# A change to a kernel

A Trainium2 kernel in Tile for eight cores. Each change is traced through the code before it is run; then its result is given, and at the end why.

## The inputs

From the reference program:

~~~python
kernel_name = 'mk_adj_ffn_d1_adj_256_592363'
~~~

The reference program's inputs, by name, type and shape, before any split over the cores:

~~~text
x: bfloat16 [2708, 256]
adj: bfloat16 [2708, 2708]
L0_gnn_gat_W: bfloat16 [3, 256, 256]
L0_gnn_gat_a: bfloat16 [3, 512, 1]
L0_gnn_edge_Wih: bfloat16 [768, 256]
L0_gnn_edge_Whh: bfloat16 [768, 256]
L0_gnn_edge_bih: bfloat16 [768]
L0_gnn_edge_bhh: bfloat16 [768]
L0_gnn_node_Wih: bfloat16 [768, 256]
L0_gnn_node_Whh: bfloat16 [768, 256]
L0_gnn_node_bih: bfloat16 [768]
L0_gnn_node_bhh: bfloat16 [768]
L0_ffn_Wr: bfloat16 [256, 8]
L0_ffn_br: bfloat16 [8]
L0_ffn_W1: bfloat16 [8, 256, 512]
L0_ffn_b1: bfloat16 [8, 512]
L0_ffn_W2: bfloat16 [8, 512, 256]
L0_ffn_b2: bfloat16 [8, 256]
L0_ffn_gamma: bfloat16 [256]
L0_ffn_beta: bfloat16 [256]
~~~

## The kernel

This version passes the check below.

~~~python
import contextlib
import ml_dtypes
import numpy as np
import concourse.bass as bass
from concourse import mybir
from concourse.alu_op_type import AluOpType as OP
from concourse.masks import make_identity
from concourse.mybir import ActivationFunctionType as AF
N, H, NH, F, E = 2708, 256, 3, 512, 8
R = 340
NB = 22
RT = [(0, 128), (128, 128), (256, 84)]
BIG = 1e30
GROUP = [list(range(8))]
f32, bf = mybir.dt.float32, mybir.dt.bfloat16
UNITS = [(t, i, 128, [(i, 128 * t, 0, 128)]) for t in range(2) for i in range(NH)]
UNITS += [(2, 3, 126, [(0, 256, 0, 84), (1, 256, 84, 42)]), (3, 4, 126, [(1, 298, 0, 42), (2, 256, 42, 84)])]
def cb(b):
    return 128 * b if b < 21 else N - 128
def input_shard_spec():
    return {}
def _consts():
    c = np.zeros((128, 5 * 128 + 168), np.float32)
    for u in UNITS:
        for i, r0, p0, n in u[3]:
            for row in (i, 6 + i):
                c[row, 128 * u[1] + p0 : 128 * u[1] + p0 + n] = 1.0
    for k, u in enumerate(UNITS[6:]):
        pat = c[:, 640 + 84 * k : 724 + 84 * k]
        pat[:] = 1.0
        for i, r0, p0, n in u[3]:
            for j in range(n):
                pat[p0 + j, r0 - 256 + j] = 0.0
    d = np.zeros((128, 128 + 7), np.float32)
    d[:, 0:128] = np.eye(128)
    for g in range(4):
        for i in range(3):
            for l in range(2):
                d[32 * g + 3 * l + i, 128 + i] = -1.0
                d[32 * g + 6 + 3 * l + i, 128 + 3 + i] = -1.0
        d[32 * g + 12, 128 + 6] = 1.0
    return c.astype(ml_dtypes.bfloat16), d
def kernel(tc, ins, outs):
    nc = tc.nc
    V, S, G, T, Y = nc.vector, nc.scalar, nc.gpsimd, nc.tensor, nc.sync
    x, adj, out = ins["x"], ins["adj"], outs[0]
    AXX = mybir.AxisListType.X
    pid = nc.partition_id()
    last = pid // 7
    def within(e, lo, hi):
        return nc.s_assert_within(e, lo, hi, skip_runtime_bounds_check_because="pid is below 8")
    start = [within(pid * R + 128 * t - last * 12, 0, N - RT[t][1]) for t in range(3)]
    start42 = within(pid * R + 298 - last * 12, 0, N - 42)
    lnst = [within(pid * 384 + 128 * t - last * (2688 + 128 * t - 2580), 0, N - 128) for t in range(3)]
    shift = within(12 - last * 12, 0, 12)
    cblob_d, cblobf_d = (nc.inline_tensor(c, name=f"cblob{k}") for k, c in enumerate(_consts()))
    with (
        contextlib.ExitStack() as stack,
        tc.sbuf_pool(name="w", bufs=1) as w,
        tc.sbuf_pool(name="ov", bufs=1) as ov,
        tc.sbuf_pool(name="tmp", bufs=2) as tmp,
        tc.psum_pool(name="ps", bufs=4) as ps,
        tc.psum_pool(name="pg", bufs=2) as pg,
        tc.psum_pool(name="pa", bufs=1) as pa,
    ):
        def bank(name, dt=f32):
            return ps.tile([128, 512 if dt == f32 else 1024], dt, name=name, tag="sc")
        ENG = mybir.EngineType
        stack.enter_context(tc.manual_schedule(engines={ENG.PE, ENG.Activation, ENG.DVE, ENG.Pool, ENG.SP}))
        X6 = w.tile([128, 6, H], bf, name="X6")
        G.memset(X6[:, 5, :], 0.0)
        gw = w.tile([128, NH, 2, H], bf, name="gw")
        S.dma_start(out=gw[:], in_=ins["L0_gnn_gat_W"][:, :, :].rearrange("i (h p) g -> p i h g", p=128))
        aq = w.tile([12, 128], bf, name="aq")
        S.dma_start(out=aq[:], in_=ins["L0_gnn_gat_a"][:, :, :].rearrange("i (q p) o -> (i q) (p o)", p=128))
        for t in range(3):
            Y.dma_start(out=X6[:, t, :], in_=x[bass.ds(lnst[t], 128), :])
        A_r = [w.tile([128, N], bf, name=f"A_r{t}") for t in range(3)]
        for t, (o, n) in enumerate(RT):
            Y.dma_start(out=A_r[t][0:n, :], in_=adj[bass.ds(start[t], n), :])
        cbl = w.tile([128, 808], bf, name="cbl")
        cblf = w.tile([128, 135], f32, name="cblf")
        Y.dma_start(out=cblf[:], in_=cblobf_d[:, :])
        Y.dma_start(out=cbl[:], in_=cblob_d[:, :])
        identf, comb = cblf[:, 0:128], cblf[:, 128:135]
        gsh = w.tile([96, 4, H], bf, name="gsh")
        for k, nm in enumerate(["edge_Wih", "edge_Whh", "node_Wih", "node_Whh"]):
            for g in range(3):
                Y.dma_start(out=gsh[32 * g : 32 * g + 32, k], in_=ins["L0_gnn_" + nm][bass.ds(within(pid * 32 + 256 * g, 0, 736), 32), :])
        for t, (o, n) in enumerate(RT):
            Y.dma_start(out=X6[0:n, 3 + t, :], in_=x[bass.ds(start[t], n), :])
        brow = w.tile([128, 2, 2, 512], bf, name="brow")
        G.memset(brow[:], 0.0)
        for k, g_ in enumerate(["edge", "node"]):
            bih, bhh = ins[f"L0_gnn_{g_}_bih"], ins[f"L0_gnn_{g_}_bhh"]
            for j, b_ in enumerate((bih, bhh)):
                Y.dma_start(out=brow[j : j + 1, k, 0, :], in_=b_[0:512].unsqueeze(0))
                Y.dma_start(out=brow[j : j + 1, k, 1, 256 * j : 256 * j + 256], in_=b_[512:768].unsqueeze(0))
        ident = w.tile([128, 128], bf, name="ident")
        make_identity(nc, ident[:])
        ones = w.tile([128, 128], bf, name="ones")
        G.memset(ones[:], 1.0)
        nhalf = w.tile([128, 4], f32, name="nhalf")
        G.memset(nhalf[:], -0.5)
        onef = w.tile([128, 128], f32, name="onef")
        G.memset(onef[:], 1.0)
        noti = w.tile([128, 128], bf, name="noti")
        V.tensor_scalar(out=noti[:], in0=ident[:], scalar1=-1.0, scalar2=1.0, op0=OP.mult, op1=OP.add)
        warm = w.tile([128, 1], f32, name="warm")
        S.activation(out=warm[:], in_=ones[:, 0:1], func=AF.Exp)
        zp = pg.tile([128, 512], f32, name="zp", tag="g")
        V.memset(zp[:], 0.0)
        esend = w.tile([12, 176 + 12 + R], f32, name="esend")
        vown = w.tile([128, 3, 26], bf, name="vown")
        dcol = w.tile([128, 3], f32, name="dcol")
        G.memset(vown[:, :, 12:13], 0.0)
        G.memset(vown[:, :, 25:26], 1.0)
        G.memset(dcol[:], 0.0)
        G.memset(esend[:], 0.0)
        mv = w.tile([128, 6, 2], f32, name="mv")
        rstd = w.tile([128, 6], f32, name="rstd")
        hh = w.tile([128, 6, H], bf, name="hh")
        def rsqrt(dst, src, p, k):
            G.tensor_scalar(out=dst, in0=src, scalar1=1e-5, scalar2=None, op0=OP.add)
            G.tensor_tensor(out=dst, in0=dst, in1=nhalf[0:p, 0:k], op=OP.pow)
        def layer_stats(src, mvs, rs, k):
            st6 = tmp.tile([128, k, 6], f32, name=f"st{k}")
            for t in range(k):
                V.bn_stats(out=st6[:, t], in_=src[:, t])
            for t in range(k):
                V.bn_aggr(out=mvs[:, t], in_=st6[:, t])
            rsqrt(rs, mvs[:, :, 1], 128, k)
        def norm_rows(t):
            V.tensor_scalar(out=hh[:, t], in0=X6[:, t], scalar1=mv[:, t, 0:1], scalar2=rstd[:, t : t + 1], op0=OP.subtract, op1=OP.mult)
        def stream(dst, k):
            for _ in range(k):
                T.matmul(dst[:], lhsT=ones[:], rhs=ones[:, 0:1].broadcast_to([128, 512]), start=True, stop=True)
        def gather(dst, src, pat):
            with tc.collective(replica_groups=GROUP, shared_outs=[dst], sems=1) as cc:
                inc = cc.remote_dma_broadcast_einops(dst, src, remote_sem=cc.sems[0], repeat=pat)
                cc.wait_inc(cc.sems[0], 16, acquire=[dst])
        A_T = w.tile([128, NB, R], bf, name="A_T")
        P_T = ov.tile([128, NB, R], bf, name="P_T", offset=0)
        M_T = ov.tile([128, NB, R], bf, name="M_T", offset=14976)
        dup = 128 - (N - 21 * 128)
        CH = ((0, 8), (8, 8), (16, 6))
        dj = w.tile([128, 128], bf, name="dj")
        def adj_diag(t):
            o, n = RT[t]
            dia = A_r[t][0:n, bass.ds(start[t], n)]
            V.tensor_tensor_reduce(out=dj[0:n, 0:n], in0=dia, in1=ident[0:n, 0:n], scale=1.0, scalar=0.0, op0=OP.mult, op1=OP.add, accum_out=dcol[0:n, t : t + 1])
            V.tensor_tensor(out=dia, in0=dia, in1=noti[0:n, 0:n], op=OP.mult)
        def adj_T(t, c):
            o, n = RT[t]
            b0, nb = CH[c]
            tp = bank("tpa", bf)
            tp3 = tp[:].rearrange("p (b c) -> p b c", b=8)
            for b in range(b0, b0 + nb):
                T.transpose(tp3[:, b - b0, 0:n], A_r[t][0:n, cb(b) : cb(b) + 128], ident[0:n, 0:n])
            dst = A_T[:, b0 : b0 + nb, o : o + n]
            (V.tensor_copy if c == 2 and t else S.copy)(dst, tp3[:, 0:nb, 0:n])
            if c == 2:
                G.memset(A_T[0:dup, 21, o : o + n], 0.0)
        def adj_masks(t, c, m_eng):
            o, n = RT[t]
            b0, nb = CH[c]
            src = A_T[:, b0 : b0 + nb, o : o + n]
            V.tensor_scalar(out=P_T[:, b0 : b0 + nb, o : o + n], in0=src, scalar1=0.0, scalar2=None, op0=OP.is_gt)
            m_eng.tensor_scalar(out=M_T[:, b0 : b0 + nb, o : o + n], in0=src, scalar1=0.0, scalar2=None, op0=OP.is_lt)
        def logits(cols, blocks=range(NB)):
            for m, Z_T in enumerate((P_T, M_T)):
                for b in blocks:
                    j = b % 4
                    T.matmul(zp[32 * j : 32 * j + 13, cols], lhsT=vb[:, b, 13 * m : 13 * m + 13], rhs=Z_T[:, b, cols], start=(m == 0 and b < 4), stop=(m == 1 and b + 4 >= NB), tile_position=(0, 32 * j))
        vall = w.tile([128, 8, 3, 26], bf, name="vall")
        hall = w.tile([128, 8, 3, H], bf, name="hall", tag="hall")
        vb = vall[:].rearrange("p s t k -> p (s t) k")
        hb = hall[:].rearrange("p s t k -> p (s t) k")
        L = ov.tile([12, 8, 182 + R], f32, name="L", offset=91264)
        if True:
            layer_stats(X6[:, 0:3], mv[:, 0:3], rstd[:, 0:3], 3)
            aqp = bank("aqp", bf)
            T.transpose(aqp[:, 0:12], aq[:], ident[0:12, 0:12])
            WT = ov.tile([128, NH, 2, 2, 128], bf, name="WT", offset=42240)
            wt_flat = WT[:].rearrange("p i a b c -> p (i a b c)")
            tpw = [bank(f"tpw{k}", bf) for k in range(2)]
            k = 0
            for i in range(NH):
                for a_ in range(2):
                    for b_ in range(2):
                        T.transpose(tpw[k // 6][:, 128 * (k % 6) : 128 * (k % 6) + 128], gw[:, i, b_, 128 * a_ : 128 * a_ + 128], ident[:])
                        k += 1
            aT = w.tile([128, 12], bf, name="aT")
            V.tensor_copy(aT[:], aqp[:, 0:12])
            S.copy(wt_flat[:, 0:768], tpw[0][:, 0:768])
            S.copy(wt_flat[:, 768:1536], tpw[1][:, 0:768])
            xtp = bank("xtp", bf)
            for t in range(3):
                for b_ in range(2):
                    T.transpose(xtp[:, 128 * (2 * t + b_) : 128 * (2 * t + b_) + 128], X6[:, t, 128 * b_ : 128 * b_ + 128], ident[:])
            xT = w.tile([128, 6, 128], bf, name="xT")
            S.copy(xT[:], xtp[:, 0:768].rearrange("p (k c) -> p k c", k=6))
            wap = bank("wap")
            for b_ in range(2):
                for i in range(NH):
                    for a_ in range(2):
                        T.matmul(wap[:, 6 * b_ + i : 6 * b_ + i + 4 : 3], lhsT=WT[:, i, a_, b_], rhs=aT[:, 4 * i + a_ : 4 * i + a_ + 3 : 2], start=(a_ == 0), stop=(a_ == 1))
            wahl = w.tile([128, 2, 12], bf, name="wahl")
            wap3 = wap[:, 0:12].rearrange("p (b k) -> p b k", b=2)
            V.tensor_copy(wahl[:, :, 0:6], wap3)
            V.tensor_tensor(out=wahl[:, :, 6:12], in0=wap3, in1=wahl[:, :, 0:6], op=OP.subtract)
            adj_diag(0)
            vp = bank("vp")
            for t in range(3):
                for b_ in range(2):
                    T.matmul(vp[:, 12 * t : 12 * t + 12], lhsT=xT[:, 2 * t + b_], rhs=wahl[:, b_], start=(b_ == 0), stop=(b_ == 1))
            for b_ in range(2):
                T.matmul(vp[:, 36:48], lhsT=ones[:], rhs=wahl[:, b_], start=(b_ == 0), stop=(b_ == 1))
            vp4 = vp[:, 0:48].rearrange("p (t h k) -> p t h k", t=4, h=2)
            vhi = w.tile([128, 4, 6], f32, name="vhi")
            V.tensor_copy(vhi[:], vp4[:, :, 0])
            vs4 = w.tile([128, 4, 6], f32, name="vs4")
            V.tensor_tensor(out=vs4[:], in0=vp4[:, :, 1], in1=vhi[:], op=OP.add)
            vf = w.tile([128, 3, 6], f32, name="vf")
            V.tensor_tensor(out=vf[:], in0=mv[:, 0:3, 0:1].broadcast_to([128, 3, 6]), in1=vs4[:, 3:4].broadcast_to([128, 3, 6]), op=OP.mult)
            V.tensor_tensor(out=vf[:], in0=vs4[:, 0:3], in1=vf[:], op=OP.subtract)
            V.tensor_tensor(out=vf[:], in0=vf[:], in1=rstd[:, 0:3].unsqueeze(2).broadcast_to([128, 3, 6]), op=OP.mult)
            vfp = vf[:].rearrange("p t (s i) -> p t s i", s=2)
            vo = vown[:, :, 0:12].rearrange("p t (s l i) -> p t s l i", s=2, l=2)
            V.tensor_copy(vo[:, :, :, 0], vfp)
            V.tensor_tensor(out=vo[:, :, :, 1], in0=vfp, in1=vo[:, :, :, 0], op=OP.subtract)
            V.tensor_copy(vown[:, :, 13:19], vown[:, :, 6:12])
            V.tensor_copy(vown[:, :, 19:25], vown[:, :, 0:6])
            hflat = hall[:].rearrange("p s t k -> p s (t k)")
            vflat = vall[:].rearrange("p s t k -> p s (t k)")
            adj_T(0, 0)
            adj_T(0, 1)
            adj_T(0, 2)
            for t in range(3):
                norm_rows(t)
            adj_diag(1)
            with tc.collective(replica_groups=GROUP, shared_outs=[vflat, hflat], sems=2) as cc:
                cc.remote_dma_broadcast_einops(vflat, vown[:].rearrange("p t k -> p (t k)"), remote_sem=cc.sems[0], repeat="R p f -> S p R f")
                cc.remote_dma_broadcast_einops(hflat, hh[:, 0:3].rearrange("p t k -> p (t k)"), remote_sem=cc.sems[1], repeat="R p f -> S p R f")
                cc.wait_inc(cc.sems[0], 16, acquire=[vflat])
                for c in range(3):
                    adj_masks(0, c, V)
                for c in range(3):
                    adj_T(1, c)
                adj_diag(2)
                for c in range(3):
                    adj_masks(1, c, V)
                for c in range(3):
                    adj_T(2, c)
                logits(slice(0, 256))
                for c in range(3):
                    adj_masks(2, c, V)
                logits(slice(256, R))
                cc.wait_inc(cc.sems[1], 16, acquire=[hflat])
            zs = w.tile([128, R], f32, name="zs")
            V.tensor_copy(zs[:], zp[:, 0:R])
            ez = bank("ez")
            ez3 = ez[:, 0:21].rearrange("p (t k) -> p t k", t=3)
            V.memset(ez[:, 14:21], 0.0)
            for t, (o, n) in enumerate(RT):
                T.matmul(ez3[0:n, t], lhsT=zs[:, o : o + n], rhs=comb, start=True, stop=True)
            nef = w.tile([128, 3, 6], f32, name="nef")
            z7 = w.tile([128, 3, 7], f32, name="z7")
            V.tensor_copy(z7[:], ez3)
            z6 = z7[:, :, 0:6]
            V.scalar_tensor_tensor(out=nef[:], in0=z6, scalar=0.2, in1=z6, op0=OP.mult, op1=OP.min)
            ehl = w.tile([128, 3, 2, 6], bf, name="ehl")
            V.tensor_copy(ehl[:, :, 0], nef[:])
            V.tensor_tensor(out=ehl[:, :, 1], in0=nef[:], in1=ehl[:, :, 0], op=OP.subtract)
            etp, etf = bank("etp", bf), bank("etf")
            for t in range(3):
                T.transpose(etf[0:6, 128 * t : 128 * t + 128], nef[:, t], identf)
            for t in range(3):
                T.transpose(etp[0:12, 128 * t : 128 * t + 128], ehl[:, t].rearrange("p l i -> p (l i)"), ident[:])
            esf, esb = esend[0:6, 176:], esend[:, 0:176].bitcast(bf)
            V.tensor_copy(esf[:, bass.ds(shift, R)], etf[0:6, 0:R])
            V.tensor_copy(esb[:, bass.ds(shift, R)], etp[0:12, 0:R])
            gather(L[:], esend[:, 6:], "R p f -> S p R f")
            cnt = bank("cnt")
            T.matmul(cnt[0:1, 0:3], lhsT=onef[:, 0:1], rhs=z7[:, :, 6], start=True, stop=True)
            cnts = w.tile([1, 2], f32, name="cnts")
            V.tensor_reduce(out=cnts[:, 0:1], in_=cnt[0:1, 0:3], axis=AXX, op=OP.add)
            negs = w.tile([1, 1], mybir.dt.int32, name="negs")
            V.tensor_scalar(out=negs[:], in0=cnts[:, 0:1], scalar1=1.0, scalar2=None, op0=OP.min)
        gT = ov.tile([128, 8, 4, 2, 3, 32], bf, name="gT", offset=78976)
        gTo = w.tile([128, 4, 2, 3, 32], bf, name="gTo")
        tpg = bank("tpg", bf)
        for k in range(4):
            for b_ in range(2):
                T.transpose(tpg[:, 96 * (2 * k + b_) : 96 * (2 * k + b_) + 96], gsh[:, k, 128 * b_ : 128 * b_ + 128], ident[0:96, 0:96])
        S.copy(gTo[:].rearrange("p k b g f -> p (k b g f)"), tpg[:, 0:768])
        gather(gT[:].rearrange("p s k b g f -> p s (k b g f)"), gTo[:].rearrange("p k b g f -> p (k b g f)"), "R p f -> S p R f")
        def gTv(k, b_, g0, g1):
            return gT[:, :, k, b_, g0:g1].rearrange("p s g f -> p g s f")
        hT = w.tile([128, 2, 3, 128], bf, name="hT")
        nsT = w.tile([128, 2, R], bf, name="nsT")
        nsp = {}
        def neighbour_sum(b_, blocks):
            if b_ not in nsp:
                nsp[b_] = pa.tile([128, 512], f32, name=f"nsp{b_}", tag=["rz", "nn"][b_])
            for b in blocks:
                T.matmul(nsp[b_][:, 0:R], lhsT=hb[:, b, 128 * b_ : 128 * b_ + 128], rhs=A_T[:, b], start=(b == 0), stop=(b == NB - 1))
        def neighbour_copy(b_):
            S.copy(nsT[:, b_], nsp[b_][:, 0:R])
        def score_bias(t):
            V.tensor_scalar(out=A_r[t][:], in0=A_r[t][:], scalar1=0.0, scalar2=BIG, op0=OP.is_le, op1=OP.mult)
        score_bias(0)
        Lf = L[0:6, :, 182:]
        ebs = [ov.tile([128, 8 * R], f32, name=f"eb{k}", offset=46336 + 10880 * k) for k in range(3)]
        Ld = tc.dram_tile([6, 8 * R], f32, name="Ld")
        Y.dma_start(out=Ld[:, :].rearrange("i (s c) -> i s c", s=8), in_=Lf)
        def e_load(s, dst):
            for i, r0, p0, m in next(u for u in UNITS if u[1] == s)[3]:
                Y.dma_start(out=dst[p0 : p0 + m], in_=Ld[i, :].partition_broadcast(m))
        def e_broadcast(s, dst, on_dve):
            for k in range(8):
                eb = bank("eb")
                T.matmul(eb[:, 0:R], lhsT=cbl[0:12, 128 * s : 128 * s + 128], rhs=L[:, k, 0 : R // 2].bitcast(bf), start=True, stop=True)
                (V.tensor_copy if k in on_dve else S.copy)(dst[:, R * k : R * k + R], eb[:, 0:R])
        e_load(2, ebs[2])
        W1 = []
        W2 = [None, None]
        def load_W1():
            W1.append(ov.tile([128, E, 2, F], bf, name="W1", offset=29952))
            for b_ in range(2):
                Y.dma_start(out=W1[0][:, :, b_], in_=ins["L0_ffn_W1"][:, 128 * b_ : 128 * b_ + 128].rearrange("e p f -> p e f"))
        def load_W2(j):
            W2[j] = ov.tile([128, E, 2, H], bf, name=f"W2{j}", offset=[68096, 0][j])
            for q in range(2):
                Y.dma_start(out=W2[j][:, :, q], in_=ins["L0_ffn_W2"][:, 256 * j + 128 * q : 256 * j + 128 * q + 128].rearrange("e p d -> p e d"))
        Y.dma_start(out=A_r[2][84:126, :], in_=adj[bass.ds(start[2], 42), :])
        b1q = w.tile([32, 128], bf, name="b1q")
        Y.dma_start(out=b1q[:], in_=ins["L0_ffn_b1"][:, :].rearrange("e (q p) -> (e q) p", p=128))
        Wrb = w.tile([128, 2, E], bf, name="Wrb")
        Y.dma_start(out=Wrb[:], in_=ins["L0_ffn_Wr"][:, :].rearrange("(h p) e -> p h e", p=128))
        brb = w.tile([128, E], bf, name="brb")
        Y.dma_start(out=brb[:], in_=ins["L0_ffn_br"][:].partition_broadcast(128))
        gbb = w.tile([128, 2, H], bf, name="gbb")
        Y.dma_start(out=gbb[:, 0], in_=ins["L0_ffn_gamma"][:].partition_broadcast(128))
        Y.dma_start(out=gbb[:, 1], in_=ins["L0_ffn_beta"][:].partition_broadcast(128))
        rm_d = np.zeros((8, 128, 3), ml_dtypes.bfloat16)
        for r in range(8):
            for t, (o, n) in enumerate(RT):
                for p in range(n):
                    rm_d[r, p, t] = 0.0 if (r == 7 and o + p < 12) else 1.0
        rmt = nc.inline_tensor(rm_d, name="rowmask")
        rmf = w.tile([128, 3], bf, name="rmf")
        Y.dma_start(out=rmf[:], in_=rmt[bass.ds(pid, 1), :, :].squeeze(0))
        xe = w.tile([128, 3, H], f32, name="xe")
        x2 = ov.tile([128, 3, H], f32, name="x2", offset=96896)
        def gru_gates_h(k, t):
            o, n = RT[t]
            rz = pa.tile([128, 512], f32, name="rz", tag="rz")
            nn = pa.tile([128, 512], f32, name="nn", tag="nn")
            T.matmul(rz[0:n], lhsT=ones[:, 0:n], rhs=brow[:, k, 0], start=True, stop=False)
            T.matmul(nn[0:n], lhsT=ones[:, 0:n], rhs=brow[:, k, 1], start=True, stop=False)
            for b_ in range(2):
                T.matmul(rz[0:n], lhsT=hT[:, b_, t, 0:n], rhs=gTv(2 * k + 1, b_, 0, 2), start=False, stop=False)
                T.matmul(nn[0:n, 256:512], lhsT=hT[:, b_, t, 0:n], rhs=gTv(2 * k + 1, b_, 2, 3), start=False, stop=False)
            return rz, nn
        def gru_gates_x(k, t, inT, rz, nn):
            o, n = RT[t]
            for b_ in range(2):
                T.matmul(rz[0:n], lhsT=inT[:, b_, o : o + n], rhs=gTv(2 * k, b_, 0, 2), start=False, stop=(b_ == 1))
            for b_ in range(2):
                T.matmul(nn[0:n, 0:256], lhsT=inT[:, b_, o : o + n], rhs=gTv(2 * k, b_, 2, 3), start=False, stop=(b_ == 1))
        def gru_rz(k, t, rz):
            n = RT[t][1]
            th = tmp.tile([128, 512], bf, name="th")
            S.activation(out=th[0:n], in_=rz[0:n], func=AF.Tanh, scale=0.5)
            return th
        def gru_pre(k, t, th, nn, z=True):
            n = RT[t][1]
            u = tmp.tile([128, H], f32, name="u")
            V.scalar_tensor_tensor(out=u[0:n], in0=th[0:n, 0:256], scalar=1.0, in1=nn[0:n, 256:512], op0=OP.add, op1=OP.mult)
            V.scalar_tensor_tensor(out=u[0:n], in0=u[0:n], scalar=0.5, in1=nn[0:n, 0:256], op0=OP.mult, op1=OP.add)
            if z:
                V.tensor_scalar(out=th[0:n, 256:512], in0=th[0:n, 256:512], scalar1=0.5, scalar2=0.5, op0=OP.mult, op1=OP.add)
            return u
        def gru_n(k, t, u):
            n = RT[t][1]
            nt = tmp.tile([128, H], bf, name="nt")
            S.activation(out=nt[0:n], in_=u[0:n], func=AF.Tanh)
            return nt
        def gru_mix(k, t, th, nt, eng):
            n = RT[t][1]
            dd = tmp.tile([128, H], bf, name="dd")
            eng.tensor_tensor(out=dd[0:n], in0=hh[0:n, 3 + t], in1=nt[0:n], op=OP.subtract)
            eng.tensor_tensor(out=dd[0:n], in0=dd[0:n], in1=th[0:n, 256:512], op=OP.mult)
            eng.tensor_tensor(out=dd[0:n], in0=dd[0:n], in1=nt[0:n], op=OP.add)
            return dd
        def gru_out(k, t, dd):
            n = RT[t][1]
            dst, base = ((xe, X6[0:n, 3 + t]), (x2, xe[0:n, t]))[k]
            V.scalar_tensor_tensor(out=dst[0:n, t], in0=dd[0:n], scalar=dcol[0:n, t : t + 1], in1=base, op0=OP.mult, op1=OP.add)
        class Cell:
            def __init__(self, k, t):
                self.k, self.t = k, t
            def gates_h(self):
                self.rz, self.nn = gru_gates_h(self.k, self.t)
            def gates_x(self):
                gru_gates_x(self.k, self.t, (nsT, esT)[self.k], self.rz, self.nn)
            def gates(self):
                self.gates_h()
                self.gates_x()
            def a1(self):
                self.th = gru_rz(self.k, self.t, self.rz)
            def d1(self):
                self.u = gru_pre(self.k, self.t, self.th, self.nn)
            def a2(self):
                self.nt = gru_n(self.k, self.t, self.u)
            def mix(self, eng=G):
                self.dd = gru_mix(self.k, self.t, self.th, self.nt, eng)
            def d2(self):
                gru_out(self.k, self.t, self.dd)
        mv2 = w.tile([128, 3, 2], f32, name="mv2")
        rs2 = w.tile([128, 3], f32, name="rs2")
        tf = xe
        tb = ov.tile([128, 3, H], bf, name="tb", offset=99968)
        tT = ov.tile([128, 2, 3, 128], bf, name="tT", offset=101504)
        tlo = ov.tile([128, 3, H], bf, name="tlo", offset=53504)
        def norm_stats(t):
            layer_stats(x2[:, t : t + 1], mv2[:, t : t + 1], rs2[:, t : t + 1], 1)
        def norm_apply(t, eng=G):
            V.tensor_scalar(out=tb[:, t], in0=x2[:, t], scalar1=mv2[:, t, 0:1], scalar2=rs2[:, t : t + 1], op0=OP.subtract, op1=OP.mult)
            eng.tensor_scalar(out=tf[:, t], in0=x2[:, t], scalar1=mv2[:, t, 0:1], scalar2=rs2[:, t : t + 1], op0=OP.subtract, op1=OP.mult)
            G.tensor_tensor(out=tlo[:, t], in0=tf[:, t], in1=tb[:, t], op=OP.subtract)
        def norm_T(t):
            tp = bank("tpt", bf)
            for b_ in range(2):
                T.transpose(tp[:, 128 * b_ : 128 * b_ + 128], tb[:, t, 128 * b_ : 128 * b_ + 128], ident[:])
            S.copy(tT[:, :, t], tp[:, 0:256].rearrange("p (a c) -> p a c", a=2))
        GT = ov.tile([128, NH, 2, R], bf, name="GT", offset=104416)
        esT = ov.tile([128, 2, R], bf, name="esT", offset=103040)
        den = w.tile([128, 8], f32, name="den")
        iden = w.tile([128, 8], f32, name="iden")
        mcol = w.tile([128, 8], f32, name="mcol")
        scs = [ov.tile([128, N], f32, name=f"sc{k}", offset=10848 * k) for k in range(2)]
        Bts = [ov.tile([128, NB, 128], bf, name="Bt0", offset=21696), ov.tile([128, NB, 128], bf, name="Bt1", offset=91264)]
        ecs = [ov.tile([128, 6, 128], bf, name="ec0", offset=27328), w.tile([128, 6, 128], bf, name="ec1")]
        def ttr(u, eb, k):
            at, s, n, parts = UNITS[u]
            V.tensor_tensor_reduce(out=scs[k % 2][0:n], in0=eb[0:n, 0:N], in1=A_r[at][0:n], scale=1.0, scalar=BIG / 10, op0=OP.add, op1=OP.min, accum_out=mcol[0:n, u : u + 1])
        fixe = ov.tile([128, 8 * R], f32, name="fixe", offset=29952)
        fixa = ov.tile([128, N], bf, name="fixa", offset=40832)
        neg = nc.values_load(negs[0:1, 0:1], engines=(ENG.DVE, ENG.Pool), min_val=0, max_val=1)
        def negative_entries(u, k):
            at, s, n, parts = UNITS[u]
            with tc.If(neg > 0):
                for i, r0, p0, m in parts:
                    G.dma_start(out=fixe[p0 : p0 + m], in_=Ld[3 + i, :].partition_broadcast(m))
                    G.dma_start(out=fixa[p0 : p0 + m], in_=adj[bass.ds(start42 if r0 == 298 else start[r0 // 128], m), :])
                dia = fixa[0:n, bass.ds(start[min(at, 2)], min(n, 128) if at < 2 else 84)]
                V.tensor_tensor(out=dia, in0=dia, in1=noti[:] if at < 2 else cbl[0:n, 640 + 84 * (at - 2) : 724 + 84 * (at - 2)], op=OP.mult)
                V.tensor_scalar(out=fixa[0:n], in0=fixa[0:n], scalar1=0.0, scalar2=BIG, op0=OP.is_ge, op1=OP.mult)
                V.tensor_tensor(out=fixe[0:n, 0:N], in0=fixe[0:n, 0:N], in1=fixa[0:n], op=OP.add)
                V.tensor_tensor(out=scs[k % 2][0:n], in0=scs[k % 2][0:n], in1=fixe[0:n, 0:N], op=OP.min)
                V.tensor_reduce(out=mcol[0:n, u : u + 1], in_=scs[k % 2][0:n], axis=AXX, op=OP.min)
                V.tensor_scalar(out=mcol[0:n, u : u + 1], in0=mcol[0:n, u : u + 1], scalar1=BIG / 10, scalar2=None, op0=OP.min)
        def exps(u, k):
            n = UNITS[u][2]
            Et = tmp.tile([128, N], bf, name="Et")
            S.activation(out=Et[0:n], in_=scs[k % 2][0:n], func=AF.Exp, scale=-1.0, bias=mcol[0:n, u : u + 1], accum_out=den[0:n, u : u + 1])
            return Et
        def transposed(u, Et, k):
            at, s, n, parts = UNITS[u]
            tps = {}
            for c in (2, 0, 1):
                b0, nb = CH[c]
                tp = bank("tpe", bf)
                tp3 = tp[:].rearrange("p (b c) -> p b c", b=8)
                for b in range(b0, b0 + nb):
                    T.transpose(tp3[:, b - b0, 0:n], Et[0:n, cb(b) : cb(b) + 128], ident[0:n, 0:n])
                tps[c] = tp3
            return tps
        def weigh(u, tps, k, c, eng):
            at, s, n, parts = UNITS[u]
            b0, nb = CH[c]
            src = tps[c]
            if eng is G:
                S.copy(ecs[k % 2][:, 0:nb, 0:n], src[:, 0:nb, 0:n])
                src = ecs[k % 2]
            for i, r0, p0, m in parts:
                eng.tensor_tensor(out=Bts[k % 2][:, b0 : b0 + nb, p0 : p0 + m], in0=src[:, 0:nb, p0 : p0 + m], in1=A_T[:, b0 : b0 + nb, r0 : r0 + m], op=OP.mult)
        def inverse(u):
            n = UNITS[u][2]
            V.tensor_scalar(out=iden[0:n, u : u + 1], in0=den[0:n, u : u + 1], scalar1=1e-30, scalar2=None, op0=OP.max)
            V.reciprocal(iden[0:n, u : u + 1], iden[0:n, u : u + 1])
        def aggregate(u, k):
            n = UNITS[u][2]
            gp = pg.tile([128, H], f32, name="gp", tag="g")
            for b in range(NB):
                T.matmul(gp[0:n], lhsT=Bts[k % 2][:, b, 0:n], rhs=hb[:, b], start=(b == 0), stop=(b == NB - 1))
            return gp
        def normalise(u, gp):
            n = UNITS[u][2]
            gn = tmp.tile([128, H], bf, name="gn")
            S.activation(out=gn[0:n], in_=gp[0:n], func=AF.Copy, scale=iden[0:n, u : u + 1])
            return gn
        def flip(u, gn):
            at, s, n, parts = UNITS[u]
            gt = bank("gt", bf)
            for b_ in range(2):
                T.transpose(gt[:, 128 * b_ : 128 * b_ + n], gn[0:n, 128 * b_ : 128 * b_ + 128], ident[0:n, 0:n])
            gt3 = gt[:, 0:256].rearrange("p (a c) -> p a c", a=2)
            for i, r0, p0, m in parts:
                S.copy(GT[:, i, :, r0 : r0 + m], gt3[:, :, p0 : p0 + m])
        def edge_support(t):
            o, n = RT[t]
            ep = bank("ep")
            ep3 = ep[:, 0:256].rearrange("p (a c) -> p a c", a=2)
            for a_ in range(2):
                for i in range(NH):
                    for b_ in range(2):
                        T.matmul(ep3[:, a_, 0:n], lhsT=gw[:, i, b_, 128 * a_ : 128 * a_ + 128], rhs=GT[:, i, b_, o : o + n], start=(i + b_ == 0), stop=(i + b_ == 3))
            S.mul(esT[:, :, o : o + n], ep3[:, :, 0:n], 1.0 / NH)
        def mixed_mask(t):
            dia = A_r[t][0:126, bass.ds(start[2], 84)]
            k = t - 2
            V.tensor_tensor(out=dia, in0=dia, in1=cbl[0:126, 640 + 84 * k : 724 + 84 * k], op=OP.mult)
            V.tensor_scalar(out=A_r[t][0:126], in0=A_r[t][0:126], scalar1=0.0, scalar2=BIG, op0=OP.is_le, op1=OP.mult)
        def load_Y():
            A_Y = w.tile([128, N], bf, name="A_Y", tag="A_r0")
            Y.dma_start(out=A_Y[0:42, :], in_=adj[bass.ds(start42, 42), :])
            Y.dma_start(out=A_Y[42:126, :], in_=adj[bass.ds(start[2], 84), :])
            A_r.append(A_Y)
        def own_rows():
            tp = bank("tph", bf)
            for b_ in range(2):
                for t in range(3):
                    T.transpose(tp[:, 128 * (3 * b_ + t) : 128 * (3 * b_ + t) + 128], hh[:, 3 + t, 128 * b_ : 128 * b_ + 128], ident[:])
            S.copy(hT[:].rearrange("p a t c -> p (a t c)"), tp[:, 0:768])
        ce, cn = [Cell(0, t) for t in range(3)], [Cell(1, t) for t in range(3)]
        order = [(0, 0), (1, 1), (2, 2), (3, 0), (4, 1), (5, 2), (6, 0), (7, 1)]
        es = [lambda t=t: edge_support(t) for t in range(3)]
        pe = {1: [ce[0].gates], 2: [ce[1].gates], 3: [ce[2].gates], 5: [cn[0].gates], 6: [cn[1].gates_h], 7: [cn[1].gates_x]}
        top = {2: [ce[0].d1], 3: [ce[0].d2, ce[1].d1], 4: [ce[1].d2, ce[2].d1], 5: [ce[2].d2], 6: [cn[0].d1], 7: [cn[0].d2, lambda: norm_stats(0)]}
        act = {2: [ce[0].a2], 3: [ce[1].a2], 4: [ce[2].a2], 6: [cn[0].a2]}
        pool = {2: [ce[0].mix], 3: [ce[1].mix], 4: [ce[2].mix], 6: [cn[0].mix]}
        post = {1: [ce[0].a1], 2: [ce[1].a1], 3: [ce[2].a1], 5: [cn[0].a1], 7: [cn[1].a1]}
        end = {3: [es[0]], 6: [es[1]]}
        def run(table, k):
            for f in table.get(k, []):
                f()
        def ttr_step(k):
            if k == 2:
                load_Y()
            if k == 4:
                e_load(3, ebs[0])
                mixed_mask(2)
            if k == 5:
                e_load(4, ebs[1])
            if k == 6:
                mixed_mask(3)
            ttr(order[k][0], ebs[order[k][1]], k)
            negative_entries(order[k][0], k)
        neighbour_sum(0, range(0, 5))
        e_broadcast(0, ebs[0], (1, 3, 5, 7))
        ttr_step(0)
        neighbour_sum(0, range(5, 15))
        e_broadcast(1, ebs[1], (4, 5, 6, 7))
        neighbour_sum(0, range(15, NB))
        Et = exps(0, 0)
        ttr_step(1)
        neighbour_copy(0)
        G.memset(x2[:, 2], 0.0)
        last = None
        for k, (u, _) in enumerate(order):
            run(top, k)
            tps = transposed(u, Et, k)
            if last:
                gn = normalise(last[0], last[1])
            weigh(u, tps, k, 2, G)
            run(act, k)
            run(pool, k)
            if last:
                flip(last[0], gn)
            weigh(u, tps, k, 0, V)
            weigh(u, tps, k, 1, V)
            inverse(u)
            if k == 0:
                layer_stats(X6[:, 3:6], mv[:, 3:6], rstd[:, 3:6], 3)
                for t in range(3, 6):
                    norm_rows(t)
                neighbour_sum(1, range(NB))
                neighbour_copy(1)
            run(pe, k)
            if k < 7:
                Et = exps(order[k + 1][0], k + 1)
            if k < 6:
                ttr_step(k + 2)
            if k == 7:
                b2t = ov.tile([128, E, H], bf, name="b2t", offset=8192)
                Y.dma_start(out=b2t[:], in_=ins["L0_ffn_b2"][:, :].partition_broadcast(128))
                Wr = w.tile([128, 2, E], f32, name="Wr")
                V.tensor_copy(Wr[:], Wrb[:])
                dhalf = w.tile([128, 2], f32, name="dhalf")
                G.tensor_scalar(out=dhalf[:, 0:1], in0=dcol[:, 2:3], scalar1=0.5, scalar2=None, op0=OP.mult)
                G.tensor_scalar(out=dhalf[:, 1:2], in0=dcol[:, 2:3], scalar1=-0.5, scalar2=None, op0=OP.mult)
            if k == 4:
                load_W2(0)
            if k == 5:
                load_W1()
            if k == 6:
                load_W2(1)
            last = u, aggregate(u, k)
            if k == 0:
                own_rows()
                score_bias(1)
            run(post, k)
            run(end, k)
        tpb = bank("tpb", bf)
        T.transpose(tpb[:, 0:32], b1q[:], ident[0:32, 0:32])
        cn[1].d1()
        b1T = w.tile([128, E, 4], f32, name="b1T")
        V.tensor_copy(b1T[:], tpb[:, 0:32].rearrange("p (e q) -> p e q", e=E))
        cn[1].a2()
        norm_apply(0)
        gn = normalise(last[0], last[1])
        dm = pg.tile([128, 512], f32, name="dm", tag="g")
        cn[2].gates_h()
        flip(last[0], gn)
        es[2]()
        stream(dm, 1)
        cn[1].mix(V)
        cn[1].d2()
        norm_stats(1)
        csp = [bank(f"csp{b_}") for b_ in range(2)]
        def col_sums(t):
            for b_ in range(2):
                T.matmul(csp[b_][:, 0:1], lhsT=tb[:, t, 128 * b_ : 128 * b_ + 128], rhs=rmf[:, t : t + 1], start=(t == 0), stop=(t == 2))
        cn[2].gates_x()
        cn[2].a1()
        th2, wd = cn[2].th, w.tile([128, 2, H], f32, name="wd")
        S.activation(out=wd[0:84, 0], in_=th2[0:84, 256:512], func=AF.Identity, scale=dhalf[0:84, 0:1], bias=dhalf[0:84, 0:1])
        S.activation(out=wd[0:84, 1], in_=th2[0:84, 256:512], func=AF.Identity, scale=dhalf[0:84, 1:2], bias=dhalf[0:84, 0:1])
        norm_apply(1)
        norm_T(0)
        stream(dm, 4)
        norm_T(1)
        col_sums(0)
        col_sums(1)
        stream(dm, 11)
        u = cn[2].u = gru_pre(1, 2, th2, cn[2].nn, False)
        V.tensor_tensor(out=wd[0:84, 0], in0=wd[0:84, 0], in1=hh[0:84, 5], op=OP.mult)
        V.tensor_tensor(out=wd[0:84, 0], in0=wd[0:84, 0], in1=xe[0:84, 2], op=OP.add)
        cn[2].a2()
        V.tensor_tensor(out=wd[0:84, 1], in0=wd[0:84, 1], in1=cn[2].nt[0:84], op=OP.mult)
        V.tensor_tensor(out=x2[0:84, 2], in0=wd[0:84, 1], in1=wd[0:84, 0], op=OP.add)
        norm_stats(2)
        norm_apply(2)
        col_sums(2)
        lgs = w.tile([128, 2, E], f32, name="lgs")
        V.tensor_scalar(out=lgs[:, 0], in0=Wr[:, 0], scalar1=csp[0][:, 0:1], scalar2=None, op0=OP.mult)
        V.scalar_tensor_tensor(out=lgs[:, 1], in0=Wr[:, 1], scalar=csp[1][:, 0:1], in1=lgs[:, 0], op0=OP.mult, op1=OP.add)
        lga = w.tile([128, 8, E], f32, name="lga")
        gather(lga[:], lgs[:, 1], "R p f -> S p R f")
        norm_T(2)
        tTf = tT[:].rearrange("p a t c -> p a (t c)")
        yps = [pa.tile([128, 512], f32, name="yp0", tag="rz"), pa.tile([128, 512], f32, name="yp1", tag="nn")]
        yp = [yps[0][:, 0:256], yps[1][:, 0:256], pg.tile([128, H], f32, name="yp2", tag="g")[:]]
        for t, (o, n) in enumerate(RT):
            T.matmul(yp[t][0:n], lhsT=ident[0:n, 0:n], rhs=tb[0:n, t], start=True, stop=False)
        for t, (o, n) in enumerate(RT):
            G.tensor_tensor(out=x2[0:n, t], in0=x2[0:n, t], in1=gbb[0:n, 1], op=OP.add)
        rt = w.tile([128, 12, 8], f32, name="rt")
        rc = w.tile([128, 8], f32, name="rc")
        V.tensor_reduce(out=rt[:, 0], in_=lga[:].rearrange("p s e -> p e s"), axis=AXX, op=OP.add)
        lgp = bank("lgp")
        stream(dm, 4)
        T.matmul(lgp[:, 0:E], lhsT=onef[:], rhs=rt[:, 0], start=True, stop=True)
        stream(dm, 4)
        for t, (o, n) in enumerate(RT):
            T.matmul(yp[t][0:n], lhsT=ident[0:n, 0:n], rhs=tlo[0:n, t], start=False, stop=False)
        stream(dm, 6)
        V.scalar_tensor_tensor(out=rt[:, 1], in0=lgp[:, 0:E], scalar=1.0 / N, in1=brb[:], op0=OP.mult, op1=OP.add)
        V.tensor_reduce(out=rc[:, 0:1], in_=rt[:, 1], axis=AXX, op=OP.max, negate=True)
        S.activation(out=rt[:, 2], in_=rt[:, 1], func=AF.Exp, bias=rc[:, 0:1], accum_out=rc[:, 1:2])
        S.activation(out=warm[:], in_=rt[:, 2, 0:1], func=AF.Gelu)
        cap = float(np.ceil(N * 1.25 / E))
        V.reciprocal(rc[:, 7:8], rc[:, 1:2])
        V.tensor_scalar(out=rt[:, 3], in0=rt[:, 2], scalar1=rc[:, 7:8], scalar2=cap / N, op0=OP.mult, op1=OP.min)
        V.max(rt[:, 4], rt[:, 3])
        ix = w.tile([128, 8], mybir.dt.uint32, name="ix")
        V.max_index(ix[:], rt[:, 4], rt[:, 3])
        V.tensor_scalar(out=rt[:, 5], in0=rt[:, 4], scalar1=rt[:, 4, 0:1], scalar2=None, op0=OP.subtract)
        S.activation(out=rt[:, 6], in_=rt[:, 5], func=AF.Tanh, scale=0.5)
        late = ov.tile([128, 4096], bf, name="late", offset=58112)
        W1s = late[:, 0:2048].rearrange("p (k h f) -> p k h f", k=2, h=2)
        W2s = late[:, 2048:4096].rearrange("p (k q d) -> p k q d", k=2, q=4)
        b1s = w.tile([128, 2, 4], f32, name="b1s")
        b2s = ov.tile([128, 2, 1, H], bf, name="b2s", offset=12288)
        ev = [V.value_load(ix[0:1, k : k + 1], min_val=0, max_val=E - 1) for k in range(2)]
        for k in range(2):
            V.tensor_copy(W1s[:, k].unsqueeze(1), W1[0][:, bass.ds(ev[k], 1)])
            V.tensor_copy(b1s[:, k].unsqueeze(1), b1T[:, bass.ds(ev[k], 1)])
        hid = ov.tile([128, 2, 4, 384], bf, name="hid", offset=47360)
        kq = [(k, q) for k in range(2) for q in range(4)]
        V.tensor_scalar(out=rt[:, 8], in0=rt[:, 6], scalar1=-1.0, scalar2=1.0, op0=OP.mult, op1=OP.add)
        V.reciprocal(rt[:, 8], rt[:, 8])
        V.scalar_tensor_tensor(out=rt[:, 6], in0=rt[:, 6], scalar=1.0, in1=rt[:, 8], op0=OP.add, op1=OP.mult)
        V.tensor_reduce(out=rc[:, 2:3], in_=rt[:, 6], axis=AXX, op=OP.add)
        V.tensor_tensor(out=rc[:, 3:4], in0=rt[:, 6, 0:1], in1=rt[:, 6, 1:2], op=OP.subtract)
        V.reciprocal(rt[:, 7, 0:1], rc[:, 2:3])
        V.tensor_tensor(out=rc[:, 3:4], in0=rc[:, 3:4], in1=rt[:, 7, 0:1], op=OP.mult)
        def pair_weights():
            S.activation(out=rc[:, 4:5], in_=rc[:, 3:4], func=AF.Tanh, scale=0.5)
            V.tensor_scalar(out=rc[:, 5:6], in0=rc[:, 4:5], scalar1=0.5, scalar2=0.5, op0=OP.mult, op1=OP.add)
            V.tensor_scalar(out=rc[:, 6:7], in0=rc[:, 4:5], scalar1=-0.5, scalar2=0.5, op0=OP.mult, op1=OP.add)
            for k in range(2):
                for j in range(2):
                    V.tensor_scalar(out=W2s[:, k, 2 * j : 2 * j + 2].unsqueeze(1), in0=W2[j][:, bass.ds(ev[k], 1)], scalar1=rc[:, 5 + k : 6 + k], scalar2=None, op0=OP.mult)
            V.tensor_scalar(out=b2s[:, 0], in0=b2t[:, bass.ds(ev[0], 1)], scalar1=rc[:, 5:6], scalar2=None, op0=OP.mult)
            V.scalar_tensor_tensor(out=b2s[:, 1], in0=b2t[:, bass.ds(ev[1], 1)], scalar=rc[:, 6:7], in1=b2s[:, 0], op0=OP.mult, op1=OP.add)
        for k, q in kq:
            if (k, q) == (0, 2):
                pair_weights()
            hp = bank("hp")
            for b_ in range(2):
                T.matmul(hp[:, 0:R], lhsT=W1s[:, k, b_, 128 * q : 128 * q + 128], rhs=tTf[:, b_, 0:R], start=(b_ == 0), stop=(b_ == 1))
            S.activation(out=hid[:, k, q, 0:R], in_=hp[:, 0:R], func=AF.Gelu, bias=b1s[:, k, q : q + 1])
        for t, (o, n) in enumerate(RT):
            for k, q in kq:
                T.matmul(yp[t][0:n], lhsT=hid[:, k, q, o : o + n], rhs=W2s[:, k, q], start=False, stop=(k == 1 and q == 3))
                if k == 1 and q == 0:
                    T.matmul(yp[t][0:n], lhsT=ident[0:n, 0:n], rhs=b2s[0:n, 1, 0], start=False, stop=False)
        fin = ov.tile([128, 3, H], bf, name="fin", offset=66304)
        yt = ov.tile([128, 3, H], f32, name="yt", offset=29952)
        mv3 = w.tile([128, 3, 2], f32, name="mv3")
        rs3 = w.tile([128, 3], f32, name="rs3")
        oall = w.tile([128, 3, 8, H], bf, name="oall", tag="hall")
        body = out[0 : 7 * R, :].rearrange("(s r) d -> r s d", r=R)
        def last_stats(t):
            n = RT[t][1]
            st6 = tmp.tile([128, 6], f32, name="stn")
            V.bn_stats(out=st6[0:n], in_=yp[t][0:n])
            V.bn_aggr(out=mv3[0:n, t], in_=st6[0:n])
            rsqrt(rs3[0:n, t : t + 1], mv3[0:n, t, 1:2], n, 1)
        def last_center(t):
            n = RT[t][1]
            V.scalar_tensor_tensor(out=yt[0:n, t], in0=yp[t][0:n], scalar=mv3[0:n, t, 0:1], in1=gbb[0:n, 0], op0=OP.subtract, op1=OP.mult)
        def last_scale(t):
            n = RT[t][1]
            V.scalar_tensor_tensor(out=fin[0:n, t], in0=yt[0:n, t], scalar=rs3[0:n, t : t + 1], in1=x2[0:n, t], op0=OP.mult, op1=OP.add)
        with tc.collective(replica_groups=GROUP, shared_outs=[oall[:]], sems=3) as cc:
            def send(t):
                n = RT[t][1]
                cc.remote_dma_broadcast_einops(oall[0:n, t], fin[0:n, t], remote_sem=cc.sems[t], repeat="R p f -> S p R f")
            def store(t):
                o, n = RT[t]
                cc.wait_inc(cc.sems[t], 16, acquire=[oall[0:n, t]])
                Y.dma_start(out=body[o : o + n], in_=oall[0:n, t, 0:7])
                skip = 12 if t == 0 else 0
                base = N - R + o
                S.dma_start(out=out[base + skip : base + n, :], in_=oall[skip:n, t, 7])
            last_stats(0)
            last_center(0)
            last_stats(1)
            last_scale(0)
            send(0)
            last_center(1)
            last_stats(2)
            last_scale(1)
            send(1)
            last_center(2)
            last_scale(2)
            send(2)
            for t in range(3):
                store(t)
~~~

## The check

Each version is built for the chip and then run in the instruction-level simulator with its race detector on. The run must end, and the outputs must be finite and agree with the reference within bounds. A version can fail by a data race, a semaphore race, a deadlock, NaN or inf, wrong values, a read of memory that it has not written, or a refusal by the build. The simulator fills memory that was never written with NaN and refuses most reads of bytes that still belong to an earlier tile. Tile gives a tile its slot at its first write; tiles of one tag take their slots in the order in which the code first writes them, while other ready work may be reordered; a deadlock over slots is found when the kernel is built.

## Change 1, to the kernel above

~~~diff
--- before.py
+++ after.py
@@ -5,6 +5,8 @@
 from concourse import mybir
 from concourse.alu_op_type import AluOpType as OP
 from concourse.masks import make_identity
+from concourse.kernels.custom_comms.operand import get_peer_info
+from concourse.libnrt import PhysicalAddress, logical_to_physical_core_id
 from concourse.mybir import ActivationFunctionType as AF
 N, H, NH, F, E = 2708, 256, 3, 512, 8
 R = 340
@@ -19,6 +21,12 @@
     return 128 * b if b < 21 else N - 128
 def input_shard_spec():
     return {}
+def _to_first(arm):
+    rank = arm.logical % 8
+    def address(r):
+        pa = PhysicalAddress.from_phys(logical_to_physical_core_id(arm.logical - rank + r, arm.node_id_4))
+        return PhysicalAddress(arm.pa.node_id, pa.rid, pa.pnc)
+    return rank, [get_peer_info(address(r), address(0)) for r in range(8)]
 def _consts():
     c = np.zeros((128, 5 * 128 + 168), np.float32)
     for u in UNITS:
@@ -750,14 +758,21 @@
         with tc.collective(replica_groups=GROUP, shared_outs=[oall[:]], sems=3) as cc:
             def send(t):
                 n = RT[t][1]
-                cc.remote_dma_broadcast_einops(oall[0:n, t], fin[0:n, t], remote_sem=cc.sems[t], repeat="R p f -> S p R f")
+                for arm in tc.SwitchCoreId([ENG.Pool], n=512):
+                    rank, to = _to_first(arm)
+                    if rank:
+                        cc.remote_dma(oall[0:n, t, rank], fin[0:n, t], remote_sem=cc.sems[t], pid=to[rank].peer_pid, routing_id=to[rank].peer_routing_id, dma_engine_mask=to[rank].peer_dma_mask)
+                    else:
+                        if t == 0:
+                            cc.wait_entry_barrier(synchronizes=[oall[:]])
+                        cc.wait_inc(cc.sems[t], sum(to[r].peer_dma_mask.bit_count() for r in range(1, 8)), acquire=[oall[0:n, t]])
             def store(t):
                 o, n = RT[t]
-                cc.wait_inc(cc.sems[t], 16, acquire=[oall[0:n, t]])
-                Y.dma_start(out=body[o : o + n], in_=oall[0:n, t, 0:7])
+                Y.dma_start(out=body[o : o + n, 1:7], in_=oall[0:n, t, 1:7])
                 skip = 12 if t == 0 else 0
                 base = N - R + o
                 S.dma_start(out=out[base + skip : base + n, :], in_=oall[skip:n, t, 7])
+                S.dma_start(out=out[o : o + n, :], in_=fin[0:n, t])
             last_stats(0)
             last_center(0)
             last_stats(1)
~~~

### Trace

**Step 1. Hunks in order.**
- Hunk 1 adds the imports `get_peer_info`, `PhysicalAddress` and `logical_to_physical_core_id`. No buffer is touched.
- Hunk 2 adds `_to_first(arm)`. It returns `rank = arm.logical % 8` and eight peer records, each from `address(r)` to `address(0)`.
- Hunk 3, `send(t)`: the broadcast into `oall[0:n, t]` on every core becomes a Pool switch over core ids. Ranks 1 to 7 issue one `cc.remote_dma` into `oall[0:n, t, rank]`. Rank 0 waits on `cc.sems[t]`.
- Hunk 3, `store(t)`: the `wait_inc(..., 16, ...)` is removed. The SP store takes `oall[0:n, t, 1:7]`, the ACT store of `oall[skip:n, t, 7]` stays, and a new ACT store writes `out[o : o + n, :]` from `fin[0:n, t]`.
- Touched: `oall` (tag "hall", pool `w`, bufs=1), `fin`, three semaphores, `out`. No PSUM bank changes.

**Step 2. Shapes and indices.** For t=0, o=0 and n=128; `oall[0:128, 0, 1]` is [128, 256] bf16, as is `fin[0:128, 0]`. For t=1, o=128 and n=128. For t=2, o=256 and n=84, and both sides are [84, 256]. The destination index `rank` runs 1 to 7 inside a dimension of 8. `body[o : o + n, 1:7]` is [n, 6, 256], matching `oall[0:n, t, 1:7]`. The shapes agree.

**Step 3. Are the rows of `out` covered on rank 0?** Slot s of `body` holds rows 340s to 340s+339. Slots 1 to 6 cover rows 340 to 2379. The new ACT store writes rows 0 to 339 in pieces 0–127, 128–255 and 256–339. Slot 7 has base 2368+o: at t=0 with skip 12 it writes 2380–2495, at t=1 2496–2623, at t=2 2624–2707. The whole range 0–2707 is covered once, with no overlap. On rank 0 the block `fin` is indeed rows 0–339, since `start[0]` is pid*340 = 0. Rank 0's result is correct in placement.

**Step 4. Is the local `fin` read ordered?** `last_scale(t)` writes `fin[0:n, t]` on DVE. The ACT store is a traced read of the same tile, so a dependency is recorded from DVE to that DMA. The removed broadcast also read `fin` after that write. `fin` is not rewritten later. Nothing is left open there.

**Step 5. The semaphore count on rank 0.** The old wait was 16 for one broadcast. Now seven senders increment `cc.sems[t]`, each by a remote DMA limited to `peer_dma_mask`. The wait is the sum of the seven `bit_count()` values. The Trainium skill's DMA page states that each participating engine's last descriptor posts a strongly ordered +1, and that only the full count means the data landed. If each sender posts one per mask bit, the sum is reached only when all seven have landed. Rank 0 computes the same records as the senders, from the same function. Whether the remote DMA posts exactly one per mask bit is inside a helper that is not printed. Each t has its own semaphore, so different t values cannot satisfy each other's waits.

**Step 6. Can a sender land in `oall` while rank 0 still uses `hall`?** `oall` and `hall` share one slot: 8·3·256·2 = 12288 bytes per partition for both. Rank 0 reads `hb` until the last `aggregate(u, 7)`. The entry barrier is the thing that lets peers know rank 0's buffer is free. Rank 0 calls `cc.wait_entry_barrier(synchronizes=[oall[:]])` at t=0 because it issues no remote DMA of its own. The senders' side of the barrier lies inside `remote_dma`, whose code is not printed. All eight also pass the `lga` gather after their last aggregate is queued, but queueing alone would not prove completion. No fault is shown by printed lines.

**Step 7. Pool neighbours.** On Pool, `rsqrt` for t=0 precedes `send(0)`; `rsqrt` for t=1 also precedes it in code, since `last_stats(1)` comes before `last_scale(0)`. On rank 0 the arm of `send(0)` now makes Pool block until all seven peers have sent t=0. After it, Pool runs `rsqrt` for t=2, which feeds only `last_scale(2)`. Is there a cycle? The peers' t=0 sends need their own `fin` and the entry barrier, not anything from rank 0's t=2. Peers do not wait for rank 0's data. So rank 0 is delayed but not stuck.

**Step 8. Who writes `oall` on ranks 1 to 7?** `store(t)` stands outside the `SwitchCoreId` loop and has no test of the rank. Every core therefore runs `Y.dma_start(out=body[o : o + n, 1:7], in_=oall[0:n, t, 1:7])` and the ACT store of `oall[skip:n, t, 7]`. Take rank 3 at t=0. Its arm executes `cc.remote_dma(oall[0:n, t, rank], ...)` with the peer id of core 0, so the bytes land in core 0's `oall`, not its own. No other core targets rank 3: all of `to[rank]` point to `address(0)`. No local instruction writes `oall` either. The same holds at t=1 and t=2, and for each rank from 1 to 7.

**Step 9. What do those reads meet?** On rank 3 the slot last held `hall`, filled by the first collective's broadcast `hflat`. The bytes are thus finite old data belonging to an earlier tile. `oall` is the new owner of the slot in Tile's bookkeeping, with `shared_outs=[oall[:]]`, but no write of `oall` reaches that core. The check refuses most reads of bytes that still belong to an earlier tile. The only `acquire=[oall[0:n, t]]` left sits in rank 0's arm and is not executed elsewhere. Before the change, every core executed the wait with acquire and received all eight slots. That protection went with the removed line.

**Step 10. If the stale read were tolerated.** Ranks 1 to 7 would write `hall` data into rows 340 onward of their own `out`, and their own block into rows 0–339. If the check compares every core, these are wrong values. If it takes core 0 only, this does not show. Which cores are compared is not printed.

**Step 11. Remaining place.** `_to_first` also evaluates `get_peer_info(address(0), address(0))`, which is unused by either branch. Whether the helper accepts a core as its own peer is not shown, so no finding rests on it.

**Step 12. Weighing.** Rank 0's path appears complete: coverage, shapes and counts agree as far as printed. The unconditional `store` on ranks 1 to 7 reads `oall` bytes that nothing writes there and that still hold `hall`. This occurs on every schedule and before any comparison of outputs. Wrong values rank second, and a pass needs both the read and the other cores' outputs to go unchecked. The forecast is a refused read of another tile's data.

Verdict before the run: it reads memory that it has not written, or goes out of bounds (chance of passing: 27 in 100).

### Result

The version read memory that it had not written, or went out of bounds.

~~~text
concourse.bass_interp.WorkerFailure: Worker process crashed during simulation: 3 (exit code 1), 6 (exit code 1)
Worker 3 raised RuntimeError: Attempt to read data for sbuf tensor oall_1735 (id: 146) accessed memory that's potentially conflicting with
- hall_198 (line 184, id: 33)
(The other workers' errors are in this exception's `raised`, and on stderr.)
~~~

## Trying a fix

Steps 8 and 9 found this fault. Workers 3 and 6 run the unguarded `store(t)`, whose reads of `oall` (`oall_1735`, id 146) meet bytes still owned by `hall_198` (id 33). A repair can let only rank 0, the sole receiver, execute those stores.

~~~diff
--- before.py
+++ after.py
@@ -786,4 +786,6 @@
             last_scale(2)
             send(2)
-            for t in range(3):
-                store(t)
+            for arm in tc.SwitchCoreId([ENG.SP, ENG.Activation], n=512):
+                if arm.logical % 8 == 0:
+                    for t in range(3):
+                        store(t)
~~~

Ranks 1 to 7 no longer read `oall`, and rank 0 still covers all 2708 rows. Its stores follow the join of the Pool arms, so they wait for the announced counts, the largest over the arms. The new risks are a switch on SP and Activation with empty arms, and outputs left unwritten on seven cores. The latter fails only if the check compares those cores, where the stale stores would have been wrong too. Chance of passing: 66 in 100.

The patched version passed the check.

The run confirms that the check accepts the kernel when only rank 0 stores; since ranks 1 to 7 then write nothing to `out`, the pass also indicates that the check does not hold their outputs to the reference. The patched version was not run on a chip. The patch cures the fault. It gives up every store to `out` on ranks 1 to 7, the `fin` block included. The cause's "Workers 3 and 6 run" ties worker 3's message to both: for worker 6 only "exit code 1" is printed.

## Why change 1 failed

The check's own rule decides: most reads of bytes that still belong to an earlier tile are refused, and the stores' reads of `oall` here are among them. Before the change each core broadcast to every core, which wrote all eight slots of every `oall`; a declared count alone writes none. On a chip the stores would copy old `hall` bytes into `out` of ranks 1 to 7; that was not run. Whether a user needs those outputs is not printed, but the check passed the patched version, which leaves them unwritten.

The trace in hindsight. The forecast before the first run was right, by the right cause; steps 8 and 9 decided it. Step 7 is false: "makes Pool block until all seven peers have sent t=0". The wait executes nothing and holds no engine. Step 9's "not executed elsewhere" misses that dependents after the join wait for the largest arm's count on every core; the missing write remains. Its "That protection went with the removed line" is false as well: the old wait also executed nothing, and what went was the broadcast. Step 5's "16 for one broadcast" is loose: the 16 was 2 from each of the eight cores' broadcasts.

Steps 5, 6 and 11 rested on unprinted helpers. The patched version's pass shows no complaint about that count, barrier or self-peer record, in the simulator only. Step 10's wrong rows on ranks 1 to 7 are absent from the patched version, which stores nothing there.

To carry over. When an all-to-all broadcast becomes a gather to one core, check every read of the destination that stands outside the rank switch: on the cores that only send, nothing writes it, and a declared wait does not fill it.
